# A change to a kernel

A Trainium2 kernel in raw Bass. Each change is traced through the code before it is run; then its result is given, and at the end why.

## The inputs

The reference program's inputs, by name, type and shape:

~~~text
L0_attn_x: float32 [8, 256, 128]
L0_attn_Wq: float32 [128, 1024]
L0_attn_Wkv: float32 [128, 512]
L0_attn_Wo: float32 [1024, 128]
L0_attn_bo: float32 [128]
L0_ffn_weight: float32 [128, 128]
L0_ffn_bias: float32 [128]
L1_attn_w_in_local: float32 [384, 128]
L1_attn_b_in_local: float32 [384]
L1_attn_w_out_local: float32 [128, 128]
L1_attn_b_out_local: float32 [128]
L1_attn_w_in_global: float32 [384, 128]
L1_attn_b_in_global: float32 [384]
L1_attn_w_out_global: float32 [128, 128]
L1_attn_b_out_global: float32 [128]
L1_ffn_Wr: float32 [128, 8]
L1_ffn_br: float32 [8]
L1_ffn_W1: float32 [8, 128, 256]
L1_ffn_b1: float32 [8, 256]
L1_ffn_W2: float32 [8, 256, 128]
L1_ffn_b2: float32 [8, 128]
~~~

## The kernel

This version passes the check below. Parts that the changes do not touch are left out, as marked.

~~~python
from contextlib import ExitStack
import concourse.bass as bass
import numpy as np
from concourse import mybir
F32 = mybir.dt.float32
F32R = mybir.dt.float32r
ALU = mybir.AluOpType
ACT = mybir.ActivationFunctionType
AX = mybir.AxisListType
P = 128
B, N, D = 8, 256, 128
TT = N // P
HEADS, KVH, DH = 16, 4, 64
PAIRS = HEADS // 2
GROUP = HEADS // KVH
QB = 32
NBLK = D // QB
FP6_MAX = 7.5
SEG = 64
NSEG = N // SEG
LH, LD = 8, 16
LPAIRS = LH // 2
GH, GD = 4, 32
E, HID = 8, 256
HC = HID // P
SCALE = DH ** -0.5
EPS = 1e-5
FAR = 2.0 ** 100
C_COS = 0
C_ID = C_COS + 2 * N
C_HM = C_ID + P
C_GM = C_HM + LH
C_GB = C_GM + GH
C_RANK = C_GB + D
C_SAME = C_RANK + E
C_FAR = C_SAME + E
C_PART = C_FAR + E
C_COLS = C_PART + 2
# ... lines 39 to 55 left out
PE_ORDER = """
# ... lines 57 to 64 left out
ACT_ORDER = """
# ... lines 66 to 73 left out
DVE_ORDER = """
# ... lines 75 to 81 left out
POOL_ORDER = """
# ... lines 83 to 86 left out
def steps(text):
    out = []
    for word in text.split():
        kind, c = word.rstrip("'").rsplit(".", 1)
        out.append((kind, int(c), word.count("'")))
    return out
def n(b, per, k):
    return b * per + k
def first(b):
    return isinstance(b, int) and b == 0
def two_layers(nc, const, x, Wq, Wkv, Wo, bo, wf, bf, wil, bil, wol, bol, wig, big, wog, bog,
               Wr, br, W1, b1, W2, b2, out):
    ctx = ExitStack()
    def sb(name, shape, dt=F32):
        return ctx.enter_context(nc.sbuf_tensor(name, shape, dt))
    def ps(name, shape):
        return ctx.enter_context(nc.psum_tensor(name, shape, F32))
    def sem(name):
        return ctx.enter_context(nc.semaphore(name))
    with ctx:
# ... lines 107 to 112 left out
        rank = cst[:, C_RANK:C_RANK + E]
        same = cst[0:2 * E, C_SAME:C_SAME + E]
        far = cst[0:2 * E, C_FAR:C_FAR + E]
        is_hi, is_lo = cst[0:2 * E, C_PART:C_PART + 1], cst[0:2 * E, C_PART + 1:C_PART + 2]
        wq = sb("wq", [P, HEADS * DH])
        wq_hi, wq_lo = (sb(f"wq_{part}", [P, 2, HEADS * DH], F32R) for part in ("hi", "lo"))
        wkv_hi, wkv_lo = (sb(f"wkv_{part}", [P, 2 * KVH * DH], F32R) for part in ("hi", "lo"))
        wkrot_hi, wkrot_lo = (sb(f"wkrot_{part}", [P, KVH * DH], F32R) for part in ("hi", "lo"))
        wkv = sb("wkv", [P, 2 * KVH * DH])
        wo = sb("wo", [P, PAIRS, D])
        wraw = sb("wraw", [P, 9, P])
        wT = sb("wT", [P, 9, P])
        bias_rows = sb("bias_rows", [6, P])
        bias_cols = sb("bias_cols", [P, 6])
        bo_bc = sb("bo_bc", [P, D])
        bf_bc = sb("bf_bc", [P, D])
        bol_bc = sb("bol_bc", [P, D])
        bog_bc = sb("bog_bc", [P, D])
        bout_bc = sb("bout_bc", [P, D])
        bvl_bc = sb("bvl_bc", [P, D])
        bvg_bc = sb("bvg_bc", [P, D])
        br_bc = sb("br_bc", [P, E])
        wr = sb("wr", [P, E])
        w1 = sb("w1", [P, E, HID])
        w1_hi, w1_lo = (sb(f"w1_{part}", [P, E, HID], F32R) for part in ("hi", "lo"))
        w2 = sb("w2", [P, E, HC, D])
        b2s = sb("b2s", [E, D])
        b2_hi, b2_lo = (sb(f"b2_{part}", [E, D], F32R) for part in ("hi", "lo"))
        b1s = sb("b1s", [2 * E, HID])
        b1_hi = sb("b1_hi", [2 * E, HID], F32R)
        b1_lo = sb("b1_lo", [2 * E, HID])
        b1_part = sb("b1_part", [2 * E, HID])
        others = sb("others", [2 * E, E, HID], F32R)
        epow = sb("epow", [P, TT])
        WQL, WKL, WVL, WQG, WKG, WVG, WOL, WOG, WF = range(9)
        x_in = sb("x_in", [P, TT, D])
        xT_hi, xT_lo = (sb(f"xT_{part}", [P, N], F32R) for part in ("hi", "lo"))
        V = sb("V", [P, TT, KVH * DH])
        krt = sb("krt", [P, 2, 2 * N])
        krope = sb("krope", [P, 2, N])
        khi = sb("khi", [P, KVH, N], F32R)
        klo = sb("klo", [P, KVH, N], F32R)
        qrt = sb("qrt", [P, 2, 2 * N])
        qrope = sb("qrope", [P, 2, N])
        qs = sb("qs", [P, 2, 2, N], F32R)
        negmax = sb("negmax", [P, 2, 2 * TT])
        probs = sb("probs", [P, 2, 2 * TT, N])
        psums = sb("psums", [P, 2, 2 * TT])
        rsums = sb("rsums", [P, 2, 2 * TT])
        probsT = sb("probsT", [P, 2, 2, TT * N])
        oT = sb("oT", [P, PAIRS, N])
        x_res = sb("x_res", [P, TT, D])
        xb = [sb(f"xb{i}", [P, TT, D]) for i in range(2)]
        y = [sb(f"y{i}", [P, TT, D]) for i in range(2)]
# ... lines 167 to 184 left out
        x3_hi, x3_lo = (sb(f"x3_{part}", [P, N], F32R) for part in ("hi", "lo"))
# ... lines 186 to 195 left out
        means = sb("means", [P, GH, NSEG])
        qG = sb("qG", [P, NSEG])
        kG = sb("kG", [P, GH, NSEG])
        vG = sb("vG", [GH * NSEG, D])
        mG = sb("mG", [NSEG, GH])
        sG = sb("sG", [NSEG, GH * NSEG])
        eG = sb("eG", [NSEG, GH * NSEG])
        zG = sb("zG", [NSEG, GH])
        rG = sb("rG", [NSEG, GH])
        pG = sb("pG", [NSEG, GH * NSEG])
        pGT = sb("pGT", [GH * NSEG, NSEG])
        oGT = sb("oGT", [P, NSEG, SEG])
        lg = sb("lg", [P, TT, E])
        lmax = sb("lmax", [P, TT])
        lsub = sb("lsub", [P, TT, E])
        lexp = sb("lexp", [P, TT, E])
        lsum = sb("lsum", [P, TT])
        gate = sb("gate", [P, TT])
        hot = sb("hot", [P, TT, E])
        hmax = sb("hmax", [P, TT])
        onehot = sb("onehot", [P, TT, 2, E])
        onehotT = sb("onehotT", [2 * E, TT * P], F32R)
        hid = sb("hid", [P, 2, HC, N])
        moeT = sb("moeT", [P, N])
        fin = sb("fin", [P, TT, D])
        pQ = ps("pQ", [P, 2, N])
        pS = ps("pS", [P, 2, 2 * N])
        pP = ps("pP", [P, 2 * N])
        pO = ps("pO", [P, 2 * N])
        pF = ps("pF", [P, TT * D])
        pT = [ps("pT0", [P, 512]), ps("pT1", [P, 512])]
        id_load = sem("id_load")
        kv_loads = sem("kv_loads")
        q_loads = sem("q_loads")
        cst_load = sem("cst_load")
        loads = sem("loads")
        consts_ready = sem("consts_ready")
        w_hi = sem("w_hi")
        w_lo = sem("w_lo")
        w1_hi_ready = sem("w1_hi_ready")
        w1_lo_ready = sem("w1_lo_ready")
        b2_ready = sem("b2_ready")
        b1_ready = sem("b1_ready")
        setup_T = sem("setup_T")
        setup_c = sem("setup_c")
        wquant = sem("wquant")
        wfd_ready = sem("wfd_ready")
        xin_ready = sem("xin_ready")
        xTp_ready = sem("xTp_ready")
        xT_ready = sem("xT_ready")
        xTlo_ready = sem("xTlo_ready")
        Vp_ready = sem("Vp_ready")
        V_ready = sem("V_ready")
        Kp_ready = sem("Kp_ready")
        krt_ready = sem("krt_ready")
        krope_ready = sem("krope_ready")
        khi_ready = sem("khi_ready")
        klo_ready = sem("klo_ready")
        Qp_ready = sem("Qp_ready")
        qrt_ready = sem("qrt_ready")
        qrope_ready = sem("qrope_ready")
        qhi_ready = sem("qhi_ready")
        qlo_ready = sem("qlo_ready")
        Sp_ready = sem("Sp_ready")
# ... lines 260 to 325 left out
        onehotT_ready = sem("onehotT_ready")
# ... lines 327 to 331 left out
        QSTEPS = 11
        RSTEPS = 8
        stored = sem("stored")
        def pairs(t):
            return t.rearrange("p (a c) -> p a c", c=D)
        def sweep(eng, order, step):
            def turn(newest, one_back, two_back):
                for kind, c, back in steps(order):
                    b = (newest, one_back, two_back)[back]
                    if b is not None:
                        step(b, kind, c)
            turn(0, None, None)
            turn(1, 0, None)
            turn(2, 1, 0)
            with eng.Fori(3, B) as i:
                turn(i, i - 1, i - 2)
            turn(None, B - 1, B - 2)
            turn(None, None, B - 1)
        block = ctx.enter_context(nc.Block())
        attn_weights = [
            (ident, const[:, C_ID:C_ID + P], id_load), (wkv[:], Wkv, kv_loads),
            (cossin, const[:, C_COS:C_COS + 2 * N], cst_load), (wq[:], Wq, q_loads),
            (cst[:, C_ID + P:C_COLS], const[:, C_ID + P:C_COLS], cst_load),
        ]
        weights = [
            (wo[:], Wo.rearrange("(c p) n -> p c n", p=P)),
            (wraw[:, WQL:WVL + 1, :], wil.rearrange("(c p) n -> p c n", p=P)),
            (wraw[:, WQG:WVG + 1, :], wig.rearrange("(c p) n -> p c n", p=P)),
            (wraw[:, WOL, :], wol), (wraw[:, WOG, :], wog), (wraw[:, WF, :], wf),
            (bias_rows[0:3, :], bil.rearrange("(c p) -> c p", p=P)),
            (bias_rows[3:6, :], big.rearrange("(c p) -> c p", p=P)),
            (b1s[0:E, :], b1), (b1s[E:2 * E, :], b1),
            (bo_bc[:], bo.partition_broadcast(P)), (bf_bc[:], bf.partition_broadcast(P)),
            (bol_bc[:], bol.partition_broadcast(P)), (bog_bc[:], bog.partition_broadcast(P)),
            (bvl_bc[:], bil[2 * D:3 * D].partition_broadcast(P)),
            (bvg_bc[:], big[2 * D:3 * D].partition_broadcast(P)),
            (br_bc[:], br.partition_broadcast(P)),
            (wr[:], Wr), (w1[:], W1.rearrange("e p n -> p e n")),
            (w2[:], W2.rearrange("e (c p) n -> p e c n", p=P)), (b2s[:], b2),
        ]
        ALL_LOADED = 16 * len(weights)
        @block.sync
        def _(sp):
            sp.dma_start(x_in[:], x[0].rearrange("(t p) d -> p t d", p=P)).then_inc(xin_ready, 16)
            for dst, src, done in attn_weights:
                sp.dma_start(dst, src).then_inc(done, 16)
            for dst, src in weights:
                sp.dma_start(dst, src).then_inc(loads, 16)
            sp.dma_start(x_res[:], x[0].rearrange("(t p) d -> p t d", p=P)).then_inc(xres_ready, 16)
            def fetch(b, i):
                sp.wait_ge(xTp_ready, n(i, 1, 1))
                sp.dma_start(x_in[:], x[bass.ds(b, 1)].rearrange("a (t p) d -> p (a t) d", p=P)).then_inc(xin_ready, 16)
            def fetch_residual(b, i):
                sp.wait_ge(xb_ready[0], n(i, 2, 1))
                sp.dma_start(x_res[:], x[bass.ds(b, 1)].rearrange("a (t p) d -> p (a t) d", p=P)).then_inc(xres_ready, 16)
            def store(b):
                sp.wait_ge(xa_ready[1], n(b, 2 * TT, 2 * TT))
                sp.dma_start(out[bass.ds(b, 1)].rearrange("a (t p) d -> p (a t) d", p=P), fin[:]).then_inc(stored, 16)
            fetch(1, 0)
            fetch_residual(1, 0)
            fetch(2, 1)
            with sp.Fori(2, B - 1) as i:
                fetch_residual(i, i - 1)
                fetch(i + 1, i)
                store(i - 2)
            fetch_residual(B - 1, B - 2)
            for b in range(B - 3, B):
                store(b)
            sp.wait_ge(stored, 16 * B)
        @block.gpsimd
        def _(pool):
            g = nc.gpsimd
            g.memset(epow[:], -0.5).then_inc(consts_ready, 1)
            g.memset(vL[:], 0.0).then_inc(consts_ready, 1)
            pool.wait_ge(consts_ready, 2)
            g.memset(vL[0:SEG, :, :, 0, LD:LD + 1], 1.0).then_inc(consts_ready, 1)
            g.memset(vL[SEG:P, :, :, 1, LD:LD + 1], 1.0).then_inc(consts_ready, 1)
            pool.wait_ge(consts_ready, 4)
            def rsqrt(b, k):
                i, j = k // 2, k % 2
                pool.wait_ge(mv_ready[i], n(b, 2, j + 1))
                if j or not first(b):
                    pool.wait_ge(xa_ready[i], n(b, 2 * TT, TT * j))
                g.tensor_tensor(rstd[i][:], var[i][:], epow[:], ALU.pow).then_inc(rstd_ready[i], 1)
            def residual(b, k, src, bias):
                i = k // 2
                if k == 1 or not first(b):
                    pool.wait_ge(y_ready[i], n(b, 2, (0, 1, -1)[k]))
                g.tensor_tensor(xb[i][:], src[:], bias[:].unsqueeze(1).to_broadcast([P, TT, D]), ALU.add).then_inc(xb_ready[i], 1)
            def step(b, kind, c):
                if kind == "w" and first(b):
                    pool.wait_ge(loads, ALL_LOADED)
                    g.tensor_tensor(bout_bc[:], bol_bc[:], bog_bc[:], ALU.add).then_inc(consts_ready, 1)
                    pool.wait_ge(consts_ready, 5)
                if kind == "krope":
                    pool.wait_ge(krt_ready, n(b, 2, 2))
                    if not first(b):
                        pool.wait_ge(klo_ready, n(b, 4, 0))
                    g.tensor_tensor(krope[:], krt[:, :, 0:N], krt[:, :, N:2 * N], ALU.add).then_inc(krope_ready, 1)
                if kind == "qrope":
                    pool.wait_ge(qrt_ready, n(b, PAIRS, c + 1))
                    if c >= 2 or not first(b):
                        pool.wait_ge(qlo_ready, n(b, 2 * PAIRS, 2 * (c - 1)))
                    g.tensor_tensor(qrope[:, c % 2, :], qrt[:, c % 2, 0:N], qrt[:, c % 2, N:2 * N],
                                    ALU.add).then_inc(qrope_ready, 1)
                if kind == "norm":
                    pool.wait_ge(rsums_ready, n(b, PAIRS, c + 1))
                    g.tensor_tensor(probs[:, c % 2], probs[:, c % 2],
                                    rsums[:, c % 2, :].unsqueeze(2).to_broadcast([P, 2 * TT, N]), ALU.mult).then_inc(probs_ready, 1)
                if kind == "f_res":
                    pool.wait_ge(xres_ready, n(b, 16, 16))
                    residual(b, 0, x_res, bo_bc)
                if kind in ("f_stats", "t_stats"):
                    rsqrt(b, c)
                blocks = lambda t: t.rearrange("p (a c) -> p a c", c=QB)
                if kind == "f_z":
                    pool.wait_ge(quant, n(b, QSTEPS, 3))
                    g.tensor_tensor(blocks(z[:]), blocks(xa[0][:].rearrange("p t d -> p (t d)")),
                                    rscale[:].unsqueeze(2).to_broadcast([P, TT * NBLK, QB]), ALU.mult).then_inc(z_ready, 1)
                if kind == "f_xd":
                    pool.wait_ge(quant, n(b, QSTEPS, QSTEPS))
                    g.tensor_tensor(blocks(xd[:].rearrange("p t d -> p (t d)")), blocks(zr[:]),
                                    scale[:].unsqueeze(2).to_broadcast([P, TT * NBLK, QB]), ALU.mult).then_inc(xd_ready, 1)
                if kind == "f_norm":
                    pool.wait_ge(xa_ready[0], n(b, 2 * TT, TT * (c + 1)))
                    residual(b, c + 1, xa[0], bf_bc if c == 0 else bout_bc)
            sweep(pool, POOL_ORDER, step)
        @block.tensor
        def _(pe):
            mm, tr = nc.tensor.matmul, nc.tensor.transpose
            def weight(k):
                if k == 0:
                    pe.wait_ge(loads, ALL_LOADED)
                if k >= 2:
                    pe.wait_ge(setup_c, k - 1)
                if k == 8:
                    tr(pT[0][:, 0:6], bias_rows[:], ident[0:6, 0:6]).then_inc(setup_T, 1)
                    return
                if k == 9:
                    pe.wait_ge(wfd_ready, 1)
                tr(pT[k % 2][:, 0:P], wraw[:, min(k, WF), :], ident).then_inc(setup_T, 1)
            def transposed(src, bank, done):
                for t in range(TT):
                    last = tr(bank[:, t * P:(t + 1) * P], src[:, t, :], ident)
                last.then_inc(done, 1)
            def split_mm(o, a_hi, a_lo, b_hi, b_lo):
                mm(o, a_hi, b_hi, start=True, stop=False)
                mm(o, a_hi, b_lo, start=False, stop=False)
                return mm(o, a_lo, b_hi, start=False, stop=True)
            def step(b, kind, c):
# ... lines 482 to 593 left out
                if kind == "t_QK":
                    pe.wait_ge(aT_ready, n(b, 3, 1))
                    mm(T0[:, 0:N], wT[:, WQL, :], aT[:], start=True, stop=True).then_inc(QLp_ready, 1)
                    mm(T1[:, 0:N], wT[:, WKL, :], aT[:], start=True, stop=True).then_inc(KLp_ready, 1)
                if kind == "t_V":
                    pe.wait_ge(qL_ready, n(b, 1, 1))
# ... lines 600 to 614 left out
                if kind == "t_Gp":
# ... lines 616 to 619 left out
                    mm(T1[0:GH * NSEG, P:2 * P], means[:].rearrange("p h s -> p (h s)"), wT[:, WVG, :],
                       start=True, stop=True).then_inc(Gp_ready, 1)
                if kind == "t_SG":
                    pe.wait_ge(sL_ready, n(b, TT, 2))
                    pe.wait_ge(G_ready, n(b, 3, 3))
                    mm(T0[0:NSEG, 0:GH * NSEG], qG[:], kG[:].rearrange("p a c -> p (a c)"), start=True, stop=True).then_inc(SGp_ready, 1)
                if kind == "t_PL":
                    pe.wait_ge(sG_ready, n(b, 1, 1))
# ... lines 628 to 646 left out
                if kind == "t_oLT":
                    pe.wait_ge(oL_ready, n(b, 1, 1))
                    transposed(oL, T0, aTp_ready)
                    pe.wait_ge(pGT_ready, n(b, 1, 1))
                    mm(T1[:, 0:NSEG], vG[:], pGT[:], start=True, stop=True).then_inc(OGp_ready, 1)
                if kind == "t_Y3":
                    pe.wait_ge(aT_ready, n(b, 3, 2))
                    pe.wait_ge(oGT_ready, n(b, 1, 1))
                    for t in range(TT):
                        mm(T0[:, t * D:(t + 1) * D], aT[:, t * P:(t + 1) * P], wT[:, WOL, :], start=True, stop=False)
                        last = mm(T0[:, t * D:(t + 1) * D],
                                  oGT[:, 2 * t:2 * t + 2, :].rearrange("p s k -> p (s k)"), wT[:, WOG, :],
                                  start=False, stop=True)
                    last.then_inc(Y3p_ready, 1)
                if kind == "t_x3T":
                    pe.wait_ge(xa_ready[1], n(b, 2 * TT, TT))
                    transposed(xa[1], T1, aTp_ready)
                if kind == "t_LG":
                    pe.wait_ge(aT_ready, n(b, 3, 3))
                    for t in range(TT):
                        last = mm(T0[:, t * E:(t + 1) * E], aT[:, t * P:(t + 1) * P], wr[:], start=True, stop=True)
                    last.then_inc(LGp_ready, 1)
                if kind == "t_1hot":
                    pe.wait_ge(x3hi_ready, n(b, 1, 1))
                    pe.wait_ge(x3lo_ready, n(b, 1, 1))
                    pe.wait_ge(route, n(b, RSTEPS, 7))
                    for t in range(TT):
                        last = tr(T1[0:2 * E, t * P:(t + 1) * P], onehot[:, t, :, :].rearrange("p a e -> p (a e)"), ident)
                    last.then_inc(HTp_ready, 1)
                if kind == "t_up":
                    if c:
                        pe.wait_ge(hid_ready, n(b, E, c))
                    else:
                        pe.wait_ge(onehotT_ready, n(b, 1, 1))
                        if first(b):
                            pe.wait_ge(w1_hi_ready, 4)
                            pe.wait_ge(w1_lo_ready, 4)
                            pe.wait_ge(b2_ready, 2)
                            pe.wait_ge(b1_ready, 4 + E)
                    for j in range(HC):
                        at, o = slice(j * P, (j + 1) * P), T0[:, j * N:(j + 1) * N]
                        mm(o, others[:, c, at], onehotT[:], start=True, stop=False)
                        mm(o, w1_hi[:, c, at], x3_hi[:], start=False, stop=False)
                        mm(o, w1_hi[:, c, at], x3_lo[:], start=False, stop=False)
                        last = mm(o, w1_lo[:, c, at], x3_hi[:], start=False, stop=True)
                    last.then_inc(Hp_ready, 1)
                if kind == "t_down":
                    o = T1[:, 0:N]
                    if c == 0:
                        mm(o, b2_hi[:], onehotT[0:E, :], start=True, stop=False)
                        mm(o, b2_lo[:], onehotT[0:E, :], start=False, stop=False)
                    pe.wait_ge(hid_ready, n(b, E, c + 1))
                    for j in range(HC):
                        last = mm(o, w2[:, c, j, :], hid[:, c % 2, j, :], start=False, stop=(c == E - 1 and j == HC - 1))
                    last.then_inc(Yp_ready, 1)
                if kind == "t_moe":
                    pe.wait_ge(moeT_ready, n(b, 1, 1))
                    for t in range(TT):
                        last = tr(T0[:, t * D:(t + 1) * D], moeT[:, t * P:(t + 1) * P], ident)
                    last.then_inc(moe_ready, 1)
            sweep(pe, PE_ORDER, step)
        @block.scalar
        def _(act):
            s = nc.scalar
            def halves(w):
                v = w.rearrange("p (h s d) -> p h s d", s=2, d=DH // 2)
                return v[:, :, 0, :], v[:, :, 1, :]
            for w, loaded, whole, rotated, scale_ in (
                    (wkv, kv_loads, wkv_hi[:], wkrot_hi[:], 1.0), (wq, q_loads, wq_hi[:, 0, :], wq_hi[:, 1, :], SCALE)):
                (s1, s2), (d1, d2) = halves(w[:, 0:rotated.shape[1]]), halves(rotated)
                act.wait_ge(loaded, 16)
                s.activation(whole, w[:], ACT.Copy, scale=scale_).then_inc(w_hi, 1)
                s.activation(d1, s2, ACT.Copy, scale=-scale_).then_inc(w_hi, 1)
                s.activation(d2, s1, ACT.Copy, scale=scale_).then_inc(w_hi, 1)
            def weight(k):
                if k >= 10:
                    at = slice((k - 10) * E // 4, (k - 9) * E // 4)
                    s.activation(w1_hi[:, at, :], w1[:, at, :], ACT.Copy).then_inc(w1_hi_ready, 1)
                    return
                act.wait_ge(setup_T, k + 1)
                if k == 8:
                    s.activation(bias_cols[:], pT[0][:, 0:6], ACT.Copy).then_inc(setup_c, 1)
                    return
                s.activation(wT[:, min(k, WF), :], pT[k % 2][:, 0:P], ACT.Copy).then_inc(setup_c, 1)
                if k == 9:
                    act.wait_ge(setup_c, 10)
            def copied(b, k, bank, readers):
                act.wait_ge(aTp_ready, n(b, 3, k + 1))
                for what, count in readers:
                    act.wait_ge(what, count)
                s.activation(aT[:], pT[bank][:, 0:N], ACT.Copy).then_inc(aT_ready, 1)
            def step(b, kind, c):
                if kind == "w" and first(b):
                    weight(c)
                if kind == "xT":
                    act.wait_ge(xTp_ready, n(b, 1, 1))
                    if not first(b):
                        act.wait_ge(Qp_ready, n(b, PAIRS, 0))
                    s.activation(xT_hi[:], pQ[:, 0, :], ACT.Copy).then_inc(xT_ready, 1)
                if kind == "Vsb":
                    act.wait_ge(Vp_ready, n(b, 1, 1))
                    s.activation(V[:].rearrange("p t d -> p (t d)"), pO[:], ACT.Copy).then_inc(V_ready, 1)
                if kind == "khi":
                    act.wait_ge(krope_ready, n(b, 1, 1))
# ... lines 751 to 753 left out
                    for o in range(2):
                        for half in range(2):
                            s.activation(kh[half * DH:(half + 1) * DH, :, o, :], krope[o * DH:(o + 1) * DH, :, :],
                                         ACT.Copy).then_inc(khi_ready, 1)
                if kind == "qhi":
                    act.wait_ge(qrope_ready, n(b, PAIRS, c + 1))
                    if c >= 2 or not first(b):
                        act.wait_ge(Sp_ready, n(b, HEADS, 2 * (c - 1)))
                    for h in range(2):
                        s.activation(qs[h * DH:(h + 1) * DH, c % 2, h, :], qrope[h * DH:(h + 1) * DH, c % 2, :],
                                     ACT.Copy).then_inc(qhi_ready, 1)
                if kind == "exp":
                    pair, h = c // 2, c % 2
# ... lines 767 to 773 left out
                if kind in ("PTeven", "PTodd"):
# ... lines 775 to 777 left out
                    act.wait_ge(PTp_ready, n(b, HEADS, 2 * c + 1 + h))
                    s.activation(probsT[:, c % 2, h, :], pP[:], ACT.Copy).then_inc((pTeven_ready, pTodd_ready)[h], 1)
                if kind == "oT":
                    act.wait_ge(Op_ready, n(b, PAIRS, c + 1))
                    if c == 0 and not first(b):
                        act.wait_ge(Wop_ready, n(b, TT, 0))
                    s.activation(oT[:, c, :], pO[:, 0:N], ACT.Copy).then_inc(oT_ready, 1)
                if kind == "f_xdTsb":
                    act.wait_ge(xdTp_ready, n(b, 1, 1))
                    if not first(b):
                        act.wait_ge(Fp_ready, n(b, 1, 0))
                    s.activation(xdTs[:], pF[:], ACT.Copy).then_inc(xdT_ready, 1)
                if kind == "t_x2Tsb":
                    copied(b, 0, 0, [] if first(b) else [(Hp_ready, n(b, E, 0))])
                if kind == "t_qL":
                    act.wait_ge(QLp_ready, n(b, 1, 1))
                    if not first(b):
                        act.wait_ge(SLp_ready, n(b, TT, 0))
                    s.activation(qL[:], pT[0][:, 0:N], ACT.Identity, bias=bias_cols[:, 0:1]).then_inc(qL_ready, 1)
                if kind == "t_expL":
                    act.wait_ge(sL_ready, n(b, TT, TT - c))
                    if not first(b):
                        act.wait_ge(PLTp_ready, n(b, TT, 0))
                    s.activation(pL[:, c, :], sL[:, c, :], ACT.Exp, scale=LD ** -0.5).then_inc(pL_ready, 1)
                if kind == "t_expG":
                    act.wait_ge(sG_ready, n(b, 1, 1))
                    if not first(b):
                        act.wait_ge(softG, n(b, 3, 0))
                    s.activation(eG[:], sG[:], ACT.Exp, scale=GD ** -0.5).then_inc(eG_ready, 1)
                if kind == "t_pLT":
                    act.wait_ge(PLTp_ready, n(b, TT, 1))
                    if not first(b):
                        act.wait_ge(OLp_ready, n(b, 1, 0))
                    s.activation(pLT[:, 0, :], pT[0][:], ACT.Copy).then_inc(pLT_ready, 1)
                if kind == "t_pLT1":
                    act.wait_ge(PLTp_ready, n(b, TT, 2))
                    s.activation(pLT[:, 1, :], pT[1][:], ACT.Copy).then_inc(pLT1_ready, 1)
                if kind == "t_oGT":
                    act.wait_ge(OGp_ready, n(b, 1, 1))
                    s.activation(oGT[:], pT[1][:, 0:NSEG].unsqueeze(2).to_broadcast([P, NSEG, SEG]), ACT.Copy).then_inc(oGT_ready, 1)
                if kind == "t_1hotsb":
                    act.wait_ge(HTp_ready, n(b, 1, 1))
                    s.activation(onehotT[:], pT[1][0:2 * E, 0:N], ACT.Copy).then_inc(onehotT_ready, 1)
                if kind == "t_oLTsb":
                    copied(b, 1, 0, [(VLp_ready, n(b, 1, 1)), (msum_ready, n(b, 1, 1))])
                if kind == "t_x3Tsb":
                    copied(b, 2, 1, [(Y3p_ready, n(b, 1, 1))])
                    s.activation(x3_hi[:], pT[1][:, 0:N], ACT.Copy).then_inc(x3hi_ready, 1)
                if kind == "t_lexp":
                    act.wait_ge(route, n(b, RSTEPS, 3))
                    s.activation(lexp[:], lsub[:], ACT.Exp).then_inc(lexp_ready, 1)
                if kind == "t_moeT":
                    act.wait_ge(Yp_ready, n(b, E, E))
                    s.activation(moeT[:], pT[1][:, 0:N], ACT.Copy).then_inc(moeT_ready, 1)
                if kind == "t_hid":
                    act.wait_ge(Hp_ready, n(b, E, c + 1))
                    if c >= 2 or not first(b):
                        act.wait_ge(Yp_ready, n(b, E, max(c - 1, 0)))
                    s.activation(hid[:, c % 2].rearrange("p j t -> p (j t)"), pT[0][:], ACT.Relu).then_inc(hid_ready, 1)
            sweep(act, ACT_ORDER, step)
        @block.vector
        def _(dve):
            v = nc.vector
            def quantise(src, dst, A, S, R, steps, b, width, parts=(0, 1, 2)):
                whole = len(parts) == 3
                count = [(0, 3, 7)[parts[0]]]
                def step(ins):
                    count[0] += 1
                    ins.then_inc(steps, 1)
                    dve.wait_ge(steps, n(b, QSTEPS, count[0]))
# ... lines 848 to 869 left out
            for k, w, hi, lo, rotated, scale_ in (
                    (0, wkv[:], wkv_hi[:], wkv_lo[:], wkrot_lo[:], 1.0),
                    (3, wq[:], wq_hi[:, 0, :], wq_lo[:, 0, :], wq_lo[:, 1, :], SCALE)):
                dve.wait_ge(w_hi, k + 1)
                v.scalar_tensor_tensor(lo, w, scale_, hi, ALU.mult, ALU.subtract).then_inc(w_lo, 1)
                dve.wait_ge(w_lo, k + 1)
                sv, dv = (t.rearrange("p (h s d) -> p h s d", s=2, d=DH // 2) for t in (lo[:, 0:rotated.shape[1]], rotated))
                v.tensor_scalar(dv[:, :, 0, :], sv[:, :, 1, :], -1.0, None, ALU.mult).then_inc(w_lo, 1)
                v.tensor_copy(dv[:, :, 1, :], sv[:, :, 0, :]).then_inc(w_lo, 1)
            dve.wait_ge(cst_load, 32)
            def weight(k):
                if k == 0:
                    dve.wait_ge(loads, ALL_LOADED)
                    quantise(wraw[:, WF, :], wraw[:, WF, :], amax[:, 0:NBLK], scale[:, 0:NBLK], rscale[:, 0:NBLK],
                             wquant, 0, D).then_inc(wfd_ready, 1)
                if 1 <= k <= 4:
                    at = slice((k - 1) * E // 4, k * E // 4)
                    dve.wait_ge(w1_hi_ready, k)
                    v.tensor_tensor(w1_lo[:, at, :], w1[:, at, :], w1_hi[:, at, :], ALU.subtract).then_inc(w1_lo_ready, 1)
                if k == 5:
                    v.tensor_copy(b1_hi[:], b1s[:]).then_inc(b1_ready, 1)
                    dve.wait_ge(b1_ready, 1)
                    v.tensor_tensor(b1_lo[:], b1s[:], b1_hi[:], ALU.subtract).then_inc(b1_ready, 1)
                    v.tensor_scalar(b1_part[:], b1_hi[:], is_hi, None, ALU.mult).then_inc(b1_ready, 1)
                    dve.wait_ge(b1_ready, 3)
                    v.scalar_tensor_tensor(b1_part[:], b1_lo[:], is_lo, b1_part[:], ALU.mult, ALU.add).then_inc(b1_ready, 1)
                    dve.wait_ge(b1_ready, 4)
                if k in (6, 7):
                    for e in range((k - 6) * E // 2, (k - 5) * E // 2):
                        v.tensor_scalar(others[:, e, :], b1_part[:], same[:, e:e + 1], far[:, e:e + 1], ALU.mult,
                                        ALU.add).then_inc(b1_ready, 1)
                if k == 8:
                    v.tensor_copy(b2_hi[:], b2s[:]).then_inc(b2_ready, 1)
                    dve.wait_ge(b2_ready, 1)
                    v.tensor_tensor(b2_lo[:], b2s[:], b2_hi[:], ALU.subtract).then_inc(b2_ready, 1)
                if k == 9:
                    dve.wait_ge(wfd_ready, 1)
                    dve.wait_ge(setup_c, 10)
                    dve.wait_ge(consts_ready, 5)
            def statistics(b, k, addend=None):
                i, j = k // 2, k % 2
                if k < 3:
                    if j or not first(b):
                        dve.wait_ge(xa_ready[i], n(b, 2 * TT, TT * j))
                    dve.wait_ge(xb_ready[i], n(b, (2, 1)[i], j + 1))
                    v.tensor_tensor(y[i][:], addend, xb[i][:], ALU.add).then_inc(y_ready[i], 1)
                dve.wait_ge(y_ready[i], n(b, 2, j + 1))
                for t in range(TT):
                    v.bn_stats(stats[i][:, t, :], y[i][:, t, :]).then_inc(stats_ready[i], 1)
                dve.wait_ge(stats_ready[i], n(b, 2 * TT, TT * (j + 1)))
                v.tensor_tensor(gap[i][:], stats[i][:, :, 1], stats[i][:, :, 4], ALU.subtract).then_inc(gap_ready[i], 1)
                v.scalar_tensor_tensor(both[i][:, :, 1], stats[i][:, :, 2], EPS * D, stats[i][:, :, 5], ALU.add,
                                       ALU.add).then_inc(both_ready[i], 1)
                dve.wait_ge(gap_ready[i], n(b, 4, 2 * j + 1))
                v.scalar_tensor_tensor(gap2[i][:], gap[i][:], 0.25, gap[i][:], ALU.mult, ALU.mult).then_inc(gap_ready[i], 1)
                v.tensor_tensor(both[i][:, :, 0], stats[i][:, :, 1], stats[i][:, :, 4], ALU.add).then_inc(both_ready[i], 1)
                dve.wait_ge(gap_ready[i], n(b, 4, 2 * j + 2))
                v.scalar_tensor_tensor(var[i][:], both[i][:, :, 1], 1.0 / D, gap2[i][:], ALU.mult, ALU.add).then_inc(mv_ready[i], 1)
                dve.wait_ge(both_ready[i], n(b, 4, 2 * j + 2))
                v.tensor_scalar(mean[i][:], both[i][:, :, 0], 0.5, None, ALU.mult).then_inc(mean_ready[i], 1)
            def normalise(b, k, dst):
                i, j = k // 2, k % 2
                dve.wait_ge(mean_ready[i], n(b, 2, j + 1))
                dve.wait_ge(rstd_ready[i], n(b, 2, j + 1))
                if k == 0 and not first(b):
                    dve.wait_ge(aTp_ready, n(b, 3, -2))
                    dve.wait_ge(xb_ready[1], n(b, 1, 0))
                if k == 3 and not first(b):
                    dve.wait_ge(stored, n(b, 16, 0))
                for t in range(TT):
                    v.tensor_scalar(dst[:, t, :], y[i][:, t, :], mean[i][:, t:t + 1], rstd[i][:, t:t + 1], ALU.subtract,
                                    ALU.mult).then_inc(xa_ready[i], 1)
            def step(b, kind, c):
                T0, T1 = pT[0], pT[1]
# ... lines 944 to 953 left out
                if kind == "krt":
                    dve.wait_ge(Kp_ready, n(b, 2, c + 1))
                    if not first(b):
                        dve.wait_ge(krope_ready, n(b, 1, 0))
                    v.tensor_tensor(krt[:, c, :], pQ[:].rearrange("p a c -> p (a c)"), cossin, ALU.mult).then_inc(krt_ready, 1)
                if kind == "klo":
                    dve.wait_ge(khi_ready, n(b, 4, 4))
# ... lines 961 to 968 left out
                if kind == "qrt":
                    dve.wait_ge(Qp_ready, n(b, PAIRS, c + 1))
                    if c >= 2 or not first(b):
                        dve.wait_ge(qrope_ready, n(b, PAIRS, c - 1))
                    v.tensor_tensor(qrt[:, c % 2, :], pQ[:].rearrange("p a c -> p (a c)"), cossin, ALU.mult).then_inc(qrt_ready, 1)
                if kind == "qlo":
                    dve.wait_ge(qhi_ready, n(b, 2 * PAIRS, 2 * c + 2))
# ... lines 976 to 980 left out
                if kind == "max":
# ... lines 982 to 985 left out
                    v.tensor_reduce(negmax[:, pair % 2, h * TT:(h + 1) * TT], pS[:, h, :].rearrange("p (t k) -> p t k", k=N),
                                    AX.X, ALU.max, negate=True).then_inc(max_ready, 1)
                if kind == "rsums":
                    dve.wait_ge(exp_ready, n(b, TT * HEADS, 4 * (c + 1)))
# ... lines 990 to 1022 left out
                if kind == "t_means":
                    dve.wait_ge(aT_ready, n(b, 3, 1))
                    v.tensor_reduce(segsum[:], aT[:].rearrange("p (s t) -> p s t", t=SEG), AX.X, ALU.add).then_inc(segsum_ready, 1)
                    dve.wait_ge(segsum_ready, n(b, 1, 1))
                    v.tensor_scalar(means[:], segsum[:].unsqueeze(1).to_broadcast([P, GH, NSEG]), 1.0 / SEG, None,
                                    ALU.mult).then_inc(msum_ready, 1)
                if kind == "t_kL":
                    dve.wait_ge(KLp_ready, n(b, 1, 1))
                    v.scalar_tensor_tensor(kL[:], T1[:, 0:N].unsqueeze(1).to_broadcast([P, LH, N]), bias_cols[:, 1:2],
                                           headmask.unsqueeze(2).to_broadcast([P, LH, N]), ALU.add, ALU.mult).then_inc(kL_ready, 1)
                if kind == "t_vL":
                    dve.wait_ge(VLp_ready, n(b, 1, 1))
                    for o in range(2):
# ... lines 1036 to 1038 left out
                        v.tensor_tensor(vL[at, :, :, o, 0:LD], src,
                                        bias.unsqueeze(1).to_broadcast([SEG, NSEG, LPAIRS, LD]), ALU.add).then_inc(vL_ready, 1)
                if kind == "t_G":
                    dve.wait_ge(Gp_ready, n(b, 1, 1))
                    v.tensor_scalar(qG[:], T1[:, 0:NSEG], bias_cols[:, 3:4], None, ALU.add).then_inc(G_ready, 1)
                    v.scalar_tensor_tensor(kG[:], T1[:, NSEG:2 * NSEG].unsqueeze(1).to_broadcast([P, GH, NSEG]),
                                           bias_cols[:, 4:5], segmask.unsqueeze(2).to_broadcast([P, GH, NSEG]),
                                           ALU.add, ALU.mult).then_inc(G_ready, 1)
                    v.tensor_tensor(vG[:], T1[0:GH * NSEG, P:2 * P], bvg_bc[0:GH * NSEG, :], ALU.add).then_inc(vraw_ready, 1)
                    dve.wait_ge(vraw_ready, n(b, 1, 1))
                    v.tensor_tensor(vG[:], vG[:], segblock, ALU.mult).then_inc(G_ready, 1)
                if kind == "t_sL":
                    sc = pT[c][:].rearrange("p (h k) -> p h k", k=SEG)
# ... lines 1052 to 1064 left out
                if kind == "t_softG":
                    dve.wait_ge(eG_ready, n(b, 1, 1))
                    v.tensor_reduce(zG[:], heads(eG[:]), AX.X, ALU.add).then_inc(softG, 1)
                    dve.wait_ge(softG, n(b, 3, 1))
                    v.reciprocal(rG[:], zG[:]).then_inc(softG, 1)
                    dve.wait_ge(softG, n(b, 3, 2))
                    v.tensor_tensor(heads(pG[:]), heads(eG[:]), per_head(rG[:]), ALU.mult).then_inc(softG, 1)
                if kind == "t_oL":
                    o = T0[:, 0:TT * LH * (LD + 1)].rearrange("p (a d) -> p a d", d=LD + 1)
# ... lines 1074 to 1076 left out
                    v.tensor_tensor(oL[:].rearrange("p t (h d) -> p (t h) d", d=LD), o[:, :, 0:LD],
                                    rL[:].unsqueeze(2).to_broadcast([P, TT * LH, LD]), ALU.mult).then_inc(oL_ready, 1)
                    dve.wait_ge(PGTp_ready, n(b, 1, 1))
                    v.tensor_copy(pGT[:], T1[0:GH * NSEG, 0:NSEG]).then_inc(pGT_ready, 1)
                if kind == "t_route":
                    count = [0 if c == 0 else 3]
                    def mark(ins):
                        count[0] += 1
                        ins.then_inc(route, 1)
                        dve.wait_ge(route, n(b, RSTEPS, count[0]))
# ... lines 1087 to 1103 left out
_INS = ['L0_attn_x', 'L0_attn_Wq', 'L0_attn_Wkv', 'L0_attn_Wo', 'L0_attn_bo', 'L0_ffn_weight', 'L0_ffn_bias',
# ... lines 1105 to 1107 left out
def kernel(**inputs):
# ... lines 1109 to 1115 left out
    args = [nc.dram_tensor(name, a.shape, _mybir.dt.from_np(a.dtype), kind="ExternalInput").ap()
            for name, a in arrays.items()]
    out = nc.dram_tensor("out_0", (B, N, D), F32, kind="ExternalOutput").ap()
# ... lines 1119 to 1122 left out
~~~

## The check

Each version is built for the chip and then run in the instruction-level simulator with its race detector on. The run must end, and the outputs must be finite and agree with the reference within bounds. A version can fail by a data race, a semaphore race, a deadlock, NaN or inf, wrong values, a read of memory that it has not written, or a refusal by the build. The simulator fills memory that was never written with NaN and refuses most reads of bytes that still belong to an earlier tile.

## Change 1, to the kernel above

~~~diff
--- before.py
+++ after.py
@@ -136,13 +136,15 @@
         w1 = sb("w1", [P, E, HID])
         w1_hi, w1_lo = (sb(f"w1_{part}", [P, E, HID], F32R) for part in ("hi", "lo"))
         w2 = sb("w2", [P, E, HC, D])
-        b2s = sb("b2s", [E, D])
-        b2_hi, b2_lo = (sb(f"b2_{part}", [E, D], F32R) for part in ("hi", "lo"))
+        b2s = sb("b2s", [2 * E, D])
+        b2_hi = sb("b2_hi", [2 * E, D], F32R)
+        b2_lo = sb("b2_lo", [2 * E, D])
+        b2_rows = sb("b2_rows", [P, D], F32R)
         b1s = sb("b1s", [2 * E, HID])
         b1_hi = sb("b1_hi", [2 * E, HID], F32R)
         b1_lo = sb("b1_lo", [2 * E, HID])
         b1_part = sb("b1_part", [2 * E, HID])
-        others = sb("others", [2 * E, E, HID], F32R)
+        others = sb("others", [P, E, HID], F32R)
         epow = sb("epow", [P, TT])
         WQL, WKL, WVL, WQG, WKG, WVG, WOL, WOG, WF = range(9)
         x_in = sb("x_in", [P, TT, D])
@@ -214,7 +216,7 @@
         hot = sb("hot", [P, TT, E])
         hmax = sb("hmax", [P, TT])
         onehot = sb("onehot", [P, TT, 2, E])
-        onehotT = sb("onehotT", [2 * E, TT * P], F32R)
+        onehotT = sb("onehotT", [P, TT * P], F32R)
         hid = sb("hid", [P, 2, HC, N])
         moeT = sb("moeT", [P, N])
         fin = sb("fin", [P, TT, D])
@@ -235,6 +237,7 @@
         w1_hi_ready = sem("w1_hi_ready")
         w1_lo_ready = sem("w1_lo_ready")
         b2_ready = sem("b2_ready")
+        rows_zeroed = sem("rows_zeroed")
         b1_ready = sem("b1_ready")
         setup_T = sem("setup_T")
         setup_c = sem("setup_c")
@@ -367,7 +370,7 @@
             (bvg_bc[:], big[2 * D:3 * D].partition_broadcast(P)),
             (br_bc[:], br.partition_broadcast(P)),
             (wr[:], Wr), (w1[:], W1.rearrange("e p n -> p e n")),
-            (w2[:], W2.rearrange("e (c p) n -> p e c n", p=P)), (b2s[:], b2),
+            (w2[:], W2.rearrange("e (c p) n -> p e c n", p=P)), (b2s[0:E, :], b2), (b2s[E:2 * E, :], b2),
         ]
         ALL_LOADED = 16 * len(weights)
         @block.sync
@@ -404,6 +407,9 @@
             g.memset(epow[:], -0.5).then_inc(consts_ready, 1)
             g.memset(vL[:], 0.0).then_inc(consts_ready, 1)
             pool.wait_ge(consts_ready, 2)
+            g.memset(others[:], 0.0).then_inc(rows_zeroed, 1)
+            g.memset(b2_rows[:], 0.0).then_inc(rows_zeroed, 1)
+            g.memset(onehotT[:], 0.0).then_inc(rows_zeroed, 1)
             g.memset(vL[0:SEG, :, :, 0, LD:LD + 1], 1.0).then_inc(consts_ready, 1)
             g.memset(vL[SEG:P, :, :, 1, LD:LD + 1], 1.0).then_inc(consts_ready, 1)
             pool.wait_ge(consts_ready, 4)
@@ -681,7 +687,7 @@
                         if first(b):
                             pe.wait_ge(w1_hi_ready, 4)
                             pe.wait_ge(w1_lo_ready, 4)
-                            pe.wait_ge(b2_ready, 2)
+                            pe.wait_ge(b2_ready, 4)
                             pe.wait_ge(b1_ready, 4 + E)
                     for j in range(HC):
                         at, o = slice(j * P, (j + 1) * P), T0[:, j * N:(j + 1) * N]
@@ -693,8 +699,7 @@
                 if kind == "t_down":
                     o = T1[:, 0:N]
                     if c == 0:
-                        mm(o, b2_hi[:], onehotT[0:E, :], start=True, stop=False)
-                        mm(o, b2_lo[:], onehotT[0:E, :], start=False, stop=False)
+                        mm(o, b2_rows[:], onehotT[:], start=True, stop=False)
                     pe.wait_ge(hid_ready, n(b, E, c + 1))
                     for j in range(HC):
                         last = mm(o, w2[:, c, j, :], hid[:, c % 2, j, :], start=False, stop=(c == E - 1 and j == HC - 1))
@@ -817,7 +822,9 @@
                     s.activation(oGT[:], pT[1][:, 0:NSEG].unsqueeze(2).to_broadcast([P, NSEG, SEG]), ACT.Copy).then_inc(oGT_ready, 1)
                 if kind == "t_1hotsb":
                     act.wait_ge(HTp_ready, n(b, 1, 1))
-                    s.activation(onehotT[:], pT[1][0:2 * E, 0:N], ACT.Copy).then_inc(onehotT_ready, 1)
+                    if first(b):
+                        act.wait_ge(rows_zeroed, 3)
+                    s.activation(onehotT[0:2 * E, :], pT[1][0:2 * E, 0:N], ACT.Copy).then_inc(onehotT_ready, 1)
                 if kind == "t_oLTsb":
                     copied(b, 1, 0, [(VLp_ready, n(b, 1, 1)), (msum_ready, n(b, 1, 1))])
                 if kind == "t_x3Tsb":
@@ -895,13 +902,19 @@
                     v.scalar_tensor_tensor(b1_part[:], b1_lo[:], is_lo, b1_part[:], ALU.mult, ALU.add).then_inc(b1_ready, 1)
                     dve.wait_ge(b1_ready, 4)
                 if k in (6, 7):
+                    dve.wait_ge(rows_zeroed, 1)
                     for e in range((k - 6) * E // 2, (k - 5) * E // 2):
-                        v.tensor_scalar(others[:, e, :], b1_part[:], same[:, e:e + 1], far[:, e:e + 1], ALU.mult,
+                        v.tensor_scalar(others[0:2 * E, e, :], b1_part[:], same[:, e:e + 1], far[:, e:e + 1], ALU.mult,
                                         ALU.add).then_inc(b1_ready, 1)
                 if k == 8:
                     v.tensor_copy(b2_hi[:], b2s[:]).then_inc(b2_ready, 1)
                     dve.wait_ge(b2_ready, 1)
                     v.tensor_tensor(b2_lo[:], b2s[:], b2_hi[:], ALU.subtract).then_inc(b2_ready, 1)
+                    dve.wait_ge(rows_zeroed, 2)
+                    v.tensor_scalar(b2_rows[0:2 * E, :], b2_hi[:], is_hi, None, ALU.mult).then_inc(b2_ready, 1)
+                    dve.wait_ge(b2_ready, 3)
+                    v.scalar_tensor_tensor(b2_rows[0:2 * E, :], b2_lo[:], is_lo, b2_rows[0:2 * E, :], ALU.mult,
+                                           ALU.add).then_inc(b2_ready, 1)
                 if k == 9:
                     dve.wait_ge(wfd_ready, 1)
                     dve.wait_ge(setup_c, 10)
~~~

### Trace

1. The hunks in order.
 - Allocation: `b2s` grows from 8 to 16 rows. `b2_hi` becomes F32R [16, D], `b2_lo` plain F32 [16, D], and `b2_rows` is a new F32R [128, D].
 - `others` goes from 16 to 128 partitions, and so does `onehotT`.
 - A semaphore `rows_zeroed` is added.
 - `weights`: `b2` is loaded twice, to rows 0:8 and 8:16.
 - Pool: three memsets, of `others`, `b2_rows` and `onehotT`, each adding 1 to `rows_zeroed`.
 - PE: `b2_ready` wait 2 becomes 4; in `t_down` two bias matmuls become one with K=128. The `t_up` bias matmul becomes K=128 through its shapes.
 - ACT: `t_1hotsb` waits `rows_zeroed` 3 in the first batch and writes `onehotT[0:2 * E, :]`.
 - DVE: `k in (6, 7)` waits `rows_zeroed` 1 and writes 16 rows; `k == 8` adds two instructions that build `b2_rows`.

2. Space. Bytes per partition: `b2s`, `b2_hi` and `b2_lo` stay at 512 each, `others` at 8192, `onehotT` at 1024, since fewer rows reserve the same bytes. Only `b2_rows` adds 512. The total cannot be formed because some allocations are left out; the growth is small. PSUM is untouched.

3. Does the load count still match? `ALL_LOADED = 16 * len(weights)`: 21 entries gave 336, 22 give 352. Every consumer waits for `ALL_LOADED`, the full sum, so no partial DMA count can satisfy it. The new DMA targets `b2s[8:16]`, disjoint from rows 0:8. DVE `k == 0` waits for 352 before `k == 8` reads all 16 rows. PE and Pool use the same name, so no stale constant remains.

4. Pool prologue. `consts_ready` gets 1 and 2 from `epow` and `vL`, and the wait for 2 passes. The three new memsets feed only `rows_zeroed`, so the later waits for 4 and 5 keep their meaning. Is `rows_zeroed >= 1` surely met by `others`? All three increments come from one engine. The Trainium skill (GPSIMD Engine Reference) says that each core takes instructions in turn and that an instruction completes when all eight cores have. So `b2_rows` cannot complete before `others` has on each core. Values 1, 2, 3 mean `others`, `b2_rows`, `onehotT`. The three write different tensors and read nothing, so the warning about cross-core reads between consecutive Pool instructions does not apply.

5. Is the memset legal on F32R tiles? The element is 4 bytes, the target SBUF, the start partition 0, the engine GpSimd, which may write SBUF. Zero needs no rounding. No printed line of the earlier kernel memsets an F32R tensor, and the Trainium skill does not say whether memset takes this dtype. This remains a residual risk about the builder, with nothing printed that turns it into a fault.

6. `others` on DVE. At k=6, `dve.wait_ge(rows_zeroed, 1)` precedes e=0..3; at k=7 it is already met for e=4..7. Each writes rows 0:16 after the memset has landed, so write-after-write is ordered. `b1_part`, `same` and `far` all have 16 rows, matching the output. `b1_ready` ends at 4+8=12, the PE's unchanged `4 + E`. Rows 16:128 come from Pool only; PE reaches them through DVE: Pool, `rows_zeroed` 1, DVE, `b1_ready` 12, PE. The chain is complete.

7. `b2_rows` on DVE, values by hand. `tensor_copy` to `b2_hi` makes 1; the wait for 1 covers its read by the subtraction that makes `b2_lo` (2). After `rows_zeroed` 2, `tensor_scalar` reads `b2_hi`, already covered, and writes `b2_rows[0:16]` (3). `dve.wait_ge(b2_ready, 3)` covers both `b2_lo` and `b2_rows` before the fused instruction reads them; its increment makes 4. The in-place form has identical input and output addresses, elementwise. Both SBUF tensor inputs start at partition 0, so the warning about different quadrants is not met. `is_hi` and `is_lo` lie at rows 0:16 of `cst`, and `dve.wait_ge(cst_load, 32)` stands earlier.

8. PE wait. `t_up` with c=0 in batch 0 waits `b2_ready` 4, exactly the last value. Every increment of it is on DVE. The removed count 2 has no other printed user.

9. `onehotT`, first trip. ACT waits `HTp_ready` 1, then `rows_zeroed` 3, then writes `[16, 256]` from `pT[1][0:16, 0:256]`; shapes agree. PE waits `onehotT_ready` 1, so it sees ACT's rows and, by the chain through ACT, Pool's zeros in 16:128. Middle trip b=4: `first(b)` is false, so no extra wait; the wait of batch 0 came earlier on ACT. Is the rewrite safe against batch 3's K=128 reads? ACT waits `HTp_ready` 5, raised by a PE transpose in batch 4. The readers are `t_up` and `t_down` of batch 3; MATMULs complete in program order, so the question is whether those readers precede that transpose. The order text is left out, but the earlier version had the same readers and the same wait. The widened rows 16:128 are never rewritten, so the wider read adds no hazard. Last trip b=7 is alike, with value 8.

10. Values in `t_up`. K=128 adds 112 products 0·0. The finite `far` entries stay in rows 0:16. Both operands are F32R with 128 partitions, M=128, N=256, inside one 2 KiB bank at `T0[:, j * N:(j + 1) * N]`. No NaN row enters, because both operands are fully written.

11. Values in `t_down`. Before: `b2_hi`·hot + `b2_lo`·hot over rows 0:8. Now rows 0:8 hold one part and 8:16 the other, provided `is_hi` and `is_lo` split them; their contents are left out. `b1_part` is made by the same selection and multiplied by the same 16 rows, so the two halves of `onehotT` must both carry the selection for that bias. Even a swapped split would give the same sum if the halves agree. The selection's own lines are left out. `b2_lo` is now rounded to F32R when written to `b2_rows`, the rounding it received before.

12. PSUM group in `t_down`. `start=True` is on the one bias matmul, covering `T1[:, 0:256]` on all 128 partitions; the w2 matmuls follow with `start=False`, and `stop` is on the last. Removing the middle matmul removes no increment: `Yp_ready` is attached to `last` of the w2 loop. It still rises by 1 per c.

13. Could a new wait close a cycle? `rows_zeroed` depends only on Pool's prologue, whose sole preceding wait is its own `consts_ready` 2. Pool waits on no DVE or ACT work before the memsets, so both waiters are always released.

14. Weighing. The riskiest new access is PE's read of rows 16:128 of `onehotT`, written by Pool with no direct wait on PE. `act.wait_ge(rows_zeroed, 3)` ahead of ACT's increment of `onehotT_ready` closes it. Counts, shapes and arithmetic agree. What remains is the builder's view of memset on F32R, which no printed line decides. The forecast is a pass.

Verdict before the run: it passes the check (chance of passing: 77 in 100).

### Result

The version was refused by the build.

~~~text
AssertionError: memset: ap has dtype dt.float32r, which MEMSET cannot write (the compiler back end fails NEFF generation with NCC_IXCG864, an ISA check); memset a float32 bitcast of the access pattern instead, ap.bitcast(dt.float32), which fills it with the constant's float32 bits (a float32r matmul truncates the low 12 mantissa bits of whatever the tile holds)
  line 1132, in kernel: two_layers(nc, *args, out)
  line 404, in two_layers: @block.gpsimd
  line 410, in _: g.memset(others[:], 0.0).then_inc(rows_zeroed, 1)
~~~

## Trying a fix

Step 5 of the trace named memset on F32R tiles as the open risk. The message settles it: MEMSET cannot write dt.float32r, raised at line 410 for `others[:]`. The memsets of `b2_rows` and `onehotT`, also F32R, repeat the slip, so all three need a float32 bitcast.

~~~diff
--- before.py
+++ after.py
@@ -408,7 +408,7 @@
             g.memset(vL[:], 0.0).then_inc(consts_ready, 1)
             pool.wait_ge(consts_ready, 2)
-            g.memset(others[:], 0.0).then_inc(rows_zeroed, 1)
-            g.memset(b2_rows[:], 0.0).then_inc(rows_zeroed, 1)
-            g.memset(onehotT[:], 0.0).then_inc(rows_zeroed, 1)
+            g.memset(others[:].bitcast(F32), 0.0).then_inc(rows_zeroed, 1)
+            g.memset(b2_rows[:].bitcast(F32), 0.0).then_inc(rows_zeroed, 1)
+            g.memset(onehotT[:].bitcast(F32), 0.0).then_inc(rows_zeroed, 1)
             g.memset(vL[0:SEG, :, :, 0, LD:LD + 1], 1.0).then_inc(consts_ready, 1)
             g.memset(vL[SEG:P, :, :, 1, LD:LD + 1], 1.0).then_inc(consts_ready, 1)
~~~

The bitcast keeps the bytes and shapes and changes only the dtype that the memset writes; zero has the same bits in both. Counts do not move. The remaining risks were hidden by the refusal: a builder rule that the producer of an F32R matmul operand be F32R, and the race detector's view of three unordered Pool memsets behind `rows_zeroed` waits of 1 and 2. Neither is decided by a printed line, so a pass is likely but not sure. Chance of passing: 66 in 100.

The patched version failed with a data race.

~~~text
RaceCondition: Serialization hazard (Pool instruction with Q7 core 4 writing SBUF partitions 64-79 then Pool instruction with Q7 core 0 writing SBUF partitions 64-79): the earlier instruction is Pool instruction #9 and engine Pool is only synchronized with Pool instructions through #6 when the current instruction issues; two Q7 cores both reading, or both writing, the same 16 SBUF partitions at the same time can corrupt data and hang the Pool engine (seen on trn2 hardware). Make the Pool engine wait for the earlier instruction's completion before it issues the current one.
Earlier instruction:
I-142 :  PL Memset out=[dt.float32@onehotT_set:[[256, 128], [1, 256]]] mode=Const constant=0  update:S[rows_zeroed]++1
Current instruction:
I-144 :  PL Memset out=[dt.float32@vL_set+34849:[[544, 64], [34, 16]]] mode=Const constant=1065353216  update:S[consts_ready]++1
~~~

### A second try, on top of the first

The first fault is gone: the float32 memsets build, and a race that the refusal hid now shows. The earlier instruction, I-142, is Pool #9, the memset of `onehotT` over 128 partitions from 0, where Q7 core 4 writes partitions 64-79. The current one, I-144, is the memset of `vL[SEG:P, ...]`; its operand starts at partition 64, so core 0 writes 64-79. The last wait before both is `consts_ready` 2, which leaves Pool synchronized only through #6. Change 1 set this off by putting three full-height memsets after that wait. The memsets of `others` and `b2_rows` stand there too and split the partitions the same way. The repair must make Pool wait for all three before the shifted memset: `rows_zeroed` 3, placed right after them.

~~~diff
--- before.py
+++ after.py
@@ -411,4 +411,5 @@
             g.memset(b2_rows[:].bitcast(F32), 0.0).then_inc(rows_zeroed, 1)
             g.memset(onehotT[:].bitcast(F32), 0.0).then_inc(rows_zeroed, 1)
+            pool.wait_ge(rows_zeroed, 3)
             g.memset(vL[0:SEG, :, :, 0, LD:LD + 1], 1.0).then_inc(consts_ready, 1)
             g.memset(vL[SEG:P, :, :, 1, LD:LD + 1], 1.0).then_inc(consts_ready, 1)
~~~

All three increments of `rows_zeroed` precede the wait on Pool and depend on nothing else, so 3 is reached and no cycle forms. Both `vL` memsets then follow every full-height memset. The earlier waits of DVE for 1 and 2 resemble its waits on `w_hi`, which ACT raises several times without waiting. Remaining risk lies in how Pool's increments are judged there and in the F32R values later, neither reached for certain yet. A pass is likely. Chance of passing: 83 in 100.

The patched version passed the check.

The two runs bear out each part: with the bitcasts alone the build passed and the race was reported, and with the wait added on top the check passed. The patched version was not run on a chip. The second try says that the three increments depend on nothing else, but their memsets stand behind the wait for `consts_ready` 2; Pool's own two earlier memsets raise that count, so no cycle forms all the same. The bitcasts cure the refusal and `pool.wait_ge(rows_zeroed, 3)` orders the two writers. It gives up the overlap of the three zeroing memsets with the `vL[0:SEG, ...]` one, which starts at partition 0 and did not need it. One line lower would do by the printed code (not run). All of the change's aims stay.

## Why change 1 failed

MEMSET cannot write float32r; that rule comes from the build's message. Before the change the printed writers of `F32R` tiles were ACT and DVE compute instructions, and the printed memsets went to `epow`, a default `F32` tile, and to `vL`, whose declaration is left out. All-zero bits are unaffected by the truncation of low mantissa bits.

The refusal hid a second fault. In a Pool compute instruction the Q7 cores are counted from the operand's start partition, so a memset that starts elsewhere hands the same 16 partitions to another core. Two cores must not both write them, or both read them, at the same time, even at different addresses in different tensors, and program order on Pool does not keep the cores apart. Before the change the wait for `consts_ready` 2 had finished the full-height memset of `vL`. Only the two half-height ones followed, on disjoint partitions, so no two cores met on any.

On a chip. The build refuses this version, so no program exists and nothing reaches a chip.

The trace in hindsight. Step 5 asked the right question, "Is the memset legal on F32R tiles?", and answered with 4-byte elements, SBUF placement and a zero that needs no rounding. That argument treats float32r as float32, which MEMSET does not. The printed code showed `others = sb("others", [P, E, HID], F32R)` and `g.memset(others[:], 0.0)` with no bitcast between them, so memset was a new kind of writer for the dtype among the printed lines, as step 5 itself noted.

Step 4 missed the second fault. It compared the three new memsets with one another, found different tensors and no reads, and set the cross-core warning aside. It did not compare them with the next lines, where `g.memset(vL[SEG:P, :, :, 1, LD:LD + 1], 1.0)` starts at partition 64. The hazard lies in the partitions that two cores share, not in shared bytes.

Step 14 named PE's read of rows 16:128 of `onehotT` as the riskiest access and left the dtype as the one open point, while the meeting of Pool's cores was open too. Step 3 says that every consumer waits for `ALL_LOADED`. ACT does not: its read of `w1` in `weight(k)` for `k >= 10` has no wait on `loads`, and can be covered through its earlier waits, such as those on `setup_T`, which PE raises after its own wait; the order text that would show this is left out. The recounts hold: 22 loads giving 352, `b2_ready` 4, `b1_ready` 12. Step 9 closed the reuse of `onehotT` partly because the earlier version did the same, which is not a proof.

To carry over. When a change adds a memset to pad a tile, check the tile's declared dtype against what MEMSET may write: it cannot write float32r, and for such a tile a memset on a float32 bitcast, as the message puts it, is a cure. Then compare its start partition with those of the operands that the Pool compute instructions around it write: where the starts differ and the written partitions overlap, Pool must wait for the earlier instruction, even if the tensors are different. The same holds for two such instructions that both read overlapping partitions.
